# A change to a kernel

A Trainium2 kernel in Tile for eight cores. Each change is traced through the code before it is run; then its result is given, and at the end why.

## The inputs

From the reference program:

~~~python
kernel_name = 'mk_prb_d1_jaxref_r4_d312bd'
~~~

The reference program's inputs, by name, type and shape, before any split over the cores:

~~~text
L0_attn_x: bfloat16 [8, 1024, 256]
L0_attn_Wq: bfloat16 [256, 256]
L0_attn_Wk: bfloat16 [256, 256]
L0_attn_Wv: bfloat16 [256, 256]
L0_attn_Wo: bfloat16 [256, 256]
L0_ffn_col_emb: bfloat16 [16, 256]
L0_ffn_gate_w1: bfloat16 [256, 128]
L0_ffn_gate_b1: bfloat16 [128]
L0_ffn_gate_w2: bfloat16 [128, 16]
L0_ffn_gate_b2: bfloat16 [16]
L0_ffn_W_cols: bfloat16 [16, 256, 64]
L0_ffn_b_cols: bfloat16 [16, 64]
L0_ffn_proj_w: bfloat16 [1024, 256]
L0_ffn_proj_b: bfloat16 [256]
L0_ffn_ln_g: bfloat16 [256]
L0_ffn_ln_b: bfloat16 [256]
~~~

## The kernel

This version passes the check below.

~~~python
import numpy as np
import concourse.bass as bass
from concourse import mybir
from concourse.libnrt import (
    PhysicalAddress,
    get_dma_mask_from_physical,
    logical_to_physical_core_id,
)
BF = mybir.dt.bfloat16
F32 = mybir.dt.float32
F16 = mybir.dt.float16
AF = mybir.ActivationFunctionType
OP = mybir.AluOpType
AX = mybir.AxisListType
ET = mybir.EngineType
SHIFT = 40.0
SUM_LO = 1e-32
SUM_HI = 1e35
def input_shard_spec():
    return {"L0_attn_x": (("core_a", "core_b", "hbm"), None, None)}
def _rope_tables():
    inv = 1.0 / 10000.0 ** (np.arange(0, 16, 2, dtype=np.float64) / 16)
    ang = np.outer(np.arange(1024, dtype=np.float64), inv)
    full = np.concatenate([ang, ang], axis=1).T
    full = np.tile(full, (8, 1))
    return np.stack([np.cos(full), np.sin(full)], axis=1).astype(np.float16)
def _ident_rot():
    import ml_dtypes
    m = np.zeros((128, 256), np.float32)
    m[:, :128] = np.eye(128)
    for p in range(128):
        i = p % 16
        if i < 8:
            m[p + 8, 128 + p] = -1.0
        else:
            m[p - 8, 128 + p] = 1.0
    return m.astype(ml_dtypes.bfloat16)
def _masks():
    m = np.zeros((128, 10), np.float32)
    for p in range(128):
        m[p, (p // 16) % 2] = 1.0
        m[p, 2 + p // 16] = 1.0
    return m
def _steps():
    steps = []
    for g in range(2):
        for m in range(2):
            for kb in range(6):
                steps.append(("A", 2 * g + m, [(0, g, m, 1, kb, max(4, kb), 8 - max(4, kb))]))
            steps.append(("A", 2 * g + m, [(0, g, m, 1, 6, 6, 2), (256, g, m, 1, 7, 7, 1)]))
    for g in range(2):
        for m in range(2):
            steps.append(("B", 4 + g, [(0, g, m, 1, 0, 2, 2), (256, g, m, 1, 1, 2, 2)]))
            steps.append(("B", 4 + g, [(0, g, m, 1, 2, 2, 2), (256, g, m, 1, 3, 3, 1)]))
    steps.append(("D", 6, [(0, 0, 0, 2, 0, 0, 1), (256, 1, 0, 2, 0, 0, 1)]))
    for g in range(2):
        steps.append(("C", 7 + g, [(0, g, 0, 2, 0, 1, 1), (256, g, 0, 2, 1, 1, 1)]))
    return steps
def kernel(tc, ins, outs):
    nc = tc.nc
    out = outs[0]
    I = {k[3:]: v for k, v in ins.items()}
    x = I["attn_x"]
    cs_d = nc.inline_tensor(_rope_tables())
    ir_d = nc.inline_tensor(_ident_rot())
    mk_d = nc.inline_tensor(_masks())
    with (
        tc.sbuf_pool(name="cst", bufs=1) as P1,
        tc.sbuf_pool(name="wk", bufs=3) as P2,
        tc.sbuf_pool(name="pp", bufs=6) as PP,
        tc.psum_pool(name="big", bufs=3) as PB,
        tc.psum_pool(name="av", bufs=1) as PA,
        tc.psum_pool(name="misc", bufs=1) as PM,
    ):
        def sb(shape, dt, name):
            return P1.tile(shape, dt, name=name)
        xs = sb([128, 8, 256], BF, "xs")
        xv = x[0].rearrange("(t p) d -> p t d", p=128)
        ir = sb([128, 256], BF, "ir")
        W = {n: sb([128, 2, 256], BF, n) for n in ("Wq", "Wk", "Wv", "Wo")}
        Wc = sb([128, 2, 16, 64], BF, "Wc")
        wcv = I["ffn_W_cols"][:, :, :].rearrange("c (k p) n -> k p c n", p=128)
        gw1 = sb([128, 2, 128], BF, "gw1")
        b1 = sb([128, 1], BF, "b1")
        bc8 = sb([8, 128], BF, "bc8")
        cs = sb([128, 2, 1024], F16, "cs")
        mk = sb([128, 10], F32, "mk")
        gw2 = sb([128, 16], BF, "gw2")
        ce = sb([16, 256], BF, "ce")
        gb2 = sb([128, 16], BF, "gb2")
        pw = sb([128, 8, 256], BF, "pw")
        bcs = {n: sb([128, 256], BF, n) for n in ("proj_b", "ln_g", "ln_b")}
        def kp(n):
            return I[n][:, :].rearrange("(k p) d -> p k d", p=128)
        nc.sync.dma_start(out=xs[:, 0:4, :], in_=xv[:, 0:4, :])
        nc.sync.dma_start(out=xs[:, 4:8, :], in_=xv[:, 4:8, :])
        nc.gpsimd.dma_start(out=ir[:], in_=ir_d[:, :])
        nc.sync.dma_start(out=W["Wk"][:], in_=kp("attn_Wk"))
        nc.gpsimd.dma_start(out=ce[:], in_=I["ffn_col_emb"][:, :])
        nc.gpsimd.dma_start(out=bc8[:], in_=I["ffn_b_cols"][:, :].rearrange("(j c) n -> j (c n)", c=2))
        nc.gpsimd.dma_start(out=b1[:], in_=I["ffn_gate_b1"][:].unsqueeze(1))
        nc.gpsimd.dma_start(out=mk[:], in_=mk_d[:, :])
        nc.sync.dma_start(out=W["Wq"][:], in_=kp("attn_Wq"))
        nc.sync.dma_start(out=gw1[:], in_=kp("ffn_gate_w1"))
        nc.sync.dma_start(out=Wc[:, 0], in_=wcv[0])
        nc.sync.dma_start(out=Wc[:, 1], in_=wcv[1])
        nc.sync.dma_start(out=cs[:], in_=cs_d[:, :, :])
        nc.sync.dma_start(out=W["Wv"][:], in_=kp("attn_Wv"))
        nc.sync.dma_start(out=W["Wo"][:], in_=kp("attn_Wo"))
        nc.sync.dma_start(out=gw2[:], in_=I["ffn_gate_w2"][:, :])
        nc.sync.dma_start(out=gb2[:], in_=I["ffn_gate_b2"][:].partition_broadcast(128))
        nc.sync.dma_start(out=pw[:], in_=I["ffn_proj_w"][:, :].rearrange("(j p) d -> p j d", p=128))
        for n in ("proj_b", "ln_g", "ln_b"):
            nc.sync.dma_start(out=bcs[n][:], in_=I["ffn_" + n][:].partition_broadcast(128))
        ident = ir[:, 0:128]
        eps = sb([128, 1], F32, "eps")
        nc.vector.memset(eps[:], 1e-5)
        wz = sb([128, 512], BF, "wz")
        nc.vector.memset(wz[:], 0.0)
        va = sb([128, 8, 16, 32], BF, "va")
        nc.gpsimd.memset(va[:], 1.0)
        rank16 = sb([128, 16], F32, "rank16")
        nc.gpsimd.iota(rank16[:], pattern=[[-1, 16]], base=16, channel_multiplier=0, allow_small_or_imprecise_dtypes=True)
        st = sb([128, 8, 6], F32, "st")
        mv = sb([128, 8, 2], F32, "mv")
        rstd = sb([128, 8], F32, "rstd")
        xn = sb([128, 8, 256], BF, "xn")
        xnT = sb([128, 2, 1024], BF, "xnT")
        WT = {n: sb([128, 2, 2, 2, 128], BF, n + "T") for n in ("Wq", "Wk")}
        bcT = sb([128, 8], F32, "bcT")
        hT = sb([128, 1024], BF, "hT")
        ge = sb([128, 8, 1024], BF, "ge")
        kT = sb([128, 2, 1024], BF, "kT")
        qm = sb([128, 2, 2, 1024], BF, "qm")
        junk = sb([128, 256], F32, "junk")
        sums = sb([128, 2, 2], F32, "sums")
        msq = sb([128, 2], F32, "msq")
        nmr = sb([128, 8], F32, "nmr")
        def act_stats(t):
            i = t - 6
            nc.scalar.activation(junk[:], xs[:, t, :], AF.Square, accum_out=sums[:, 1, i:i + 1])
            nc.scalar.activation(junk[:], xs[:, t, :], AF.Identity, accum_out=sums[:, 0, i:i + 1])
        def norm(t):
            nc.vector.tensor_scalar(xn[:, t, :], xs[:, t, :], mv[:, t, 0:1], rstd[:, t:t + 1], OP.subtract, OP.mult)
        def norm_act(t):
            nc.scalar.activation(xn[:, t, :], xs[:, t, :], AF.Identity, bias=nmr[:, t:t + 1], scale=rstd[:, t:t + 1])
        def xn_tr(hf, pool, tag):
            tp = pool.tile([128, 2, 512], BF, name="tp", tag=tag)
            for t in range(4):
                for k in range(2):
                    nc.tensor.transpose(tp[:, k, t * 128:(t + 1) * 128], xn[:, 4 * hf + t, k * 128:(k + 1) * 128], ident)
            tps.append(tp)
        def xn_cp(hf):
            nc.vector.tensor_copy(out=xnT[:, :, 512 * hf:512 * hf + 512], in_=tps[hf][:])
        tps = []
        wps = {}
        def wt(n):
            ps = PB.tile([128, 2, 2, 256], F32, name="wps", tag="big")
            for ki in range(2):
                for do in range(2):
                    nc.tensor.matmul(ps[:, ki, do, :], W[n][:, do, ki * 128:(ki + 1) * 128], ir[:], start=(do == 0), stop=True, skip_group_check=True)
            wps[n] = ps
        def wt_cp(n, eng):
            dst = WT[n][:].rearrange("p a b c d -> p (a b c d)")
            src = wps[n][:].rearrange("p a b c -> p (a b c)")
            if eng is nc.scalar:
                nc.scalar.activation(dst, src, AF.Copy)
            else:
                nc.vector.tensor_copy(out=dst, in_=src)
        def half_mm(dst, w_of_k, c):
            for k in range(2):
                nc.tensor.matmul(dst, w_of_k(k), xnT[:, k, c * 512:(c + 1) * 512], start=(k == 0), stop=(k == 1))
        def rope(n, g, c0, w=512, pool=PB, tag="big"):
            pa = pool.tile([128, 2, w], F32, name="pa", tag=tag)
            cc = slice(c0, c0 + w)
            for r in range(2):
                for k in range(2):
                    first = k == 0 and (w == 512 or r == 0)
                    nc.tensor.matmul(pa[:, r, :], WT[n][:, k, g, r, :], xnT[:, k, cc], start=first, stop=True, skip_group_check=True)
            t1 = P2.tile([128, 2, w], BF, name="t1", tag="t1")
            nc.vector.tensor_tensor(t1[:], pa[:], cs[:, :, cc], OP.mult)
            if n == "Wk":
                nc.vector.tensor_tensor(kT[:, g, cc], t1[:, 0, :], t1[:, 1, :], OP.add)
            else:
                qr = P2.tile([128, w], BF, name="qr", tag="qr")
                nc.vector.tensor_tensor(qr[:], t1[:, 0, :], t1[:, 1, :], OP.add)
                for m in range(2):
                    nc.vector.tensor_scalar(qm[:, g, m, cc], qr[:], mk[:, m:m + 1], None, OP.mult)
        def rope_q(n, g, quarter):
            rope(n, g, 256 * quarter, 256, PM, "misc")
        def gelu_col(j):
            pc = PB.tile([128, 2, 512], F32, name="pc", tag="big")
            for c in range(2):
                half_mm(pc[:, c, :], lambda k: Wc[:, k, 2 * j:2 * j + 2, :].rearrange("p c n -> p (c n)"), c)
            nc.scalar.activation(ge[:, j, :], pc[:].rearrange("p a b -> p (a b)"), AF.Gelu, bias=bcT[:, j:j + 1])
        f = sb([128, 8, 256], F32, "f")
        xT = sb([128, 2, 1024], BF, "xT")
        chT = sb([128, 2, 2, 16], BF, "chT")
        L = sb([128, 8, 16], F32, "L")
        fs = sb([128, 8], F32, "fs")
        wts = sb([128, 8, 16], BF, "wts")
        wT = sb([16, 1024], BF, "wT")
        wbc = sb([128, 8, 1024], BF, "wbc")
        xpb = sb([128, 8, 256], BF, "xpb")
        xlb = sb([128, 8, 256], BF, "xlb")
        wd = nc.dram_tensor("w_bounce", [16, 1024], BF)
        VOT = sb([128, 2, 2, 256], BF, "VOT")
        sq = sb([16, 256], F32, "sq")
        ss = sb([16, 1], F32, "ss")
        rn = sb([16, 1], F32, "rn")
        c1 = sb([16, 256], F32, "c1")
        sm = sb([16, 1], F32, "sm")
        hi = sb([16, 2, 256], BF, "hi")
        fst = sb([128, 8], F32, "fst")
        def bg_v(t2, pool=PM, tag="misc"):
            pv = pool.tile([128, 2, 256], F32, name="pv", tag=tag)
            for t in range(2):
                tt = 2 * t2 + t
                for k in range(2):
                    nc.tensor.matmul(pv[:, t, :], xnT[:, k, tt * 128:(tt + 1) * 128], VOT[:, 0, k, :], start=(t == 0 and k == 0), stop=True, skip_group_check=True)
            for t in range(2):
                dst = va[:, 2 * t2 + t].rearrange("p (c m) (f d) -> p c (m f) d", m=2, d=16)[:, :, 0:4:3, :]
                nc.vector.tensor_copy(out=dst, in_=pv[:, t].rearrange("p (c m d) -> p c m d", m=2, d=16))
        def bg_x(hf, pool=PM, tag="misc"):
            tp = pool.tile([128, 2, 512], BF, name="tp2", tag=tag)
            for t in range(4):
                for k in range(2):
                    nc.tensor.transpose(tp[:, k, t * 128:(t + 1) * 128], xs[:, 4 * hf + t, k * 128:(k + 1) * 128], ident)
            nc.vector.tensor_copy(out=xT[:, :, 512 * hf:512 * hf + 512], in_=tp[:])
        def bg_ce(pool, tag):
            tp = pool.tile([128, 2, 2, 16], BF, name="tpc", tag=tag)
            for k in range(2):
                for a in range(2):
                    nc.tensor.transpose(tp[:, k, a, :], hi[:, a, k * 128:(k + 1) * 128], ident[0:16, 0:16])
            nc.vector.tensor_copy(out=chT[:], in_=tp[:])
        def ce_prep():
            nc.vector.tensor_scalar(rn[:], rn[:], 1e-12, None, OP.max)
            nc.vector.reciprocal(out=rn[:], in_=rn[:])
            nc.vector.tensor_scalar(c1[:], ce[:], rn[:], None, OP.mult)
            nc.vector.tensor_reduce(out=sm[:], in_=c1[:], axis=AX.X, op=OP.add)
            nc.vector.tensor_scalar(sm[:], sm[:], 1.0 / 256, None, OP.mult)
            nc.vector.tensor_scalar(c1[:], c1[:], sm[:], None, OP.subtract)
            nc.vector.tensor_copy(out=hi[:, 0, :], in_=c1[:])
            nc.vector.tensor_tensor(hi[:, 1, :], c1[:], hi[:, 0, :], OP.subtract)
            nc.vector.tensor_tensor(fst[:], fst[:], rstd[:], OP.mult)
            nc.vector.tensor_scalar(fst[:], fst[:], 1e-12, None, OP.max)
            nc.vector.reciprocal(out=fst[:], in_=fst[:])
            nc.vector.tensor_tensor(fs[:], fst[:], rstd[:], OP.mult)
        pro = tc.manual_schedule(engines={ET.PE, ET.Activation, ET.DVE})
        pro.__enter__()
        nc.scalar.preload_act_table_set("sqrt_and_others")
        wp = PB.tile([128, 2, 512], F32, name="wp", tag="big")
        for i in range(8):
            nc.tensor.matmul(wp[:, i % 2, :], wz[:, 0:128], wz[:], start=True, stop=True)
        wt("Wk")
        wt("Wq")
        for t in range(6):
            nc.vector.bn_stats(out=st[:, t, :], in_=xs[:, t, :])
            if t:
                nc.vector.bn_aggr(out=mv[:, t - 1, :], in_=st[:, t - 1, :])
        nc.vector.bn_aggr(out=mv[:, 5, :], in_=st[:, 5, :])
        act_stats(6)
        act_stats(7)
        nc.vector.tensor_scalar(mv[:, 6:8, 0], sums[:, 0, :], 1.0 / 256, None, OP.mult)
        nc.vector.tensor_tensor(msq[:], mv[:, 6:8, 0], mv[:, 6:8, 0], OP.mult)
        nc.vector.scalar_tensor_tensor(mv[:, 6:8, 1], sums[:, 1, :], 1.0 / 256, msq[:], OP.mult, OP.subtract)
        nc.scalar.activation(rstd[:], mv[:, :, 1], AF.Sqrt, bias=eps[:])
        nc.vector.reciprocal(out=rstd[:], in_=rstd[:])
        nc.vector.scalar_tensor_tensor(nmr[:, 6:8], mv[:, 6:8, 0], -1.0, rstd[:, 6:8], OP.mult, OP.mult)
        for t in range(6):
            norm(t)
        for t in range(6, 8):
            nc.gpsimd.tensor_scalar(xn[:, t, :], xs[:, t, :], rstd[:, t:t + 1], nmr[:, t:t + 1], OP.mult, OP.add)
        nc.scalar.activation(fst[:], mv[:, :, 1], AF.Sqrt, scale=256.0)
        nc.scalar.activation(junk[0:16, :], ce[:], AF.Square, accum_out=ss[:])
        nc.scalar.activation(rn[:], ss[:], AF.Sqrt)
        nc.scalar.preload_act_table_set("gelu_and_others")
        for i in range(3):
            nc.tensor.matmul(wp[:, i % 2, :], wz[:, 0:128], wz[:], start=True, stop=True)
        xn_tr(0, PM, "misc")
        xn_cp(0)
        xn_tr(1, PA, "av")
        wt_cp("Wk", nc.scalar)
        xn_cp(1)
        wt_cp("Wq", nc.scalar)
        hps = PB.tile([128, 2, 512], F32, name="hps", tag="big")
        half_mm(hps[:, 0, :], lambda k: gw1[:, k, :], 0)
        half_mm(hps[:, 1, :], lambda k: gw1[:, k, :], 1)
        pt = PM.tile([128, 8], BF, name="pt", tag="misc")
        nc.tensor.transpose(pt[:], bc8[:], ident[0:8, 0:8])
        nc.vector.tensor_copy(out=bcT[:], in_=pt[:])
        nc.scalar.activation(hT[:], hps[:].rearrange("p a b -> p (a b)"), AF.Gelu, bias=b1[:])
        gelu_col(0)
        rope("Wk", 0, 0)
        gelu_col(1)
        rope("Wq", 0, 512)
        ce_prep()
        for j in range(2, 8):
            gelu_col(j)
            if j == 7:
                vo = PM.tile([128, 2, 2, 2, 128], BF, name="vo", tag="misc")
                for a, n in enumerate(("Wv", "Wo")):
                    for ki in range(2):
                        for do in range(2):
                            nc.tensor.transpose(vo[:, a, ki, do, :], W[n][:, do, ki * 128:(ki + 1) * 128], ident)
                nc.vector.tensor_copy(out=VOT[:].rearrange("p a b c -> p (a b c)"), in_=vo[:].rearrange("p a b c d -> p (a b c d)"))
        bg_ce(PA, "av")
        bg_v(0, PA, "av")
        bg_v(1)
        pre = nc.scalar.preload_act_table_set("natural_log_exp_and_others")
        pro.__exit__(None, None, None)
        aft = tc.issue_after(pre.ins)
        aft.__enter__()
        gl = sb([128, 8, 16], F32, "gl")
        mx = sb([128, 8], F32, "mx")
        ex = sb([128, 8, 16], F32, "ex")
        eq = sb([128, 8, 16], F32, "eq")
        mr = sb([128, 8], F32, "mr")
        se = sb([128, 8], F32, "se")
        b3 = lambda a: a.unsqueeze(1).to_broadcast([128, 8, 16])
        b8 = lambda a: a.unsqueeze(2).to_broadcast([128, 8, 16])
        pgs = []
        def gate_a(part):
            if part == 0:
                pgs.append(PM.tile([128, 8, 32], F32, name="pg", tag="misc"))
            pg = pgs[0]
            first = part == 0
            for t in range(4 * part, 4 * part + 4):
                tt = slice(t * 128, (t + 1) * 128)
                nc.tensor.matmul(pg[:, t, 16:32], hT[:, tt], gw2[:], start=first, stop=True, skip_group_check=True)
                first = False
                for k in range(2):
                    for a in range(2):
                        nc.tensor.matmul(pg[:, t, 0:16], xT[:, k, tt], chT[:, k, a, :], start=False, stop=True, skip_group_check=True)
            if part == 0:
                return
            nc.vector.tensor_tensor(gl[:], pg[:, :, 16:32], b3(gb2[:]), OP.add)
            nc.vector.tensor_tensor(L[:], pg[:, :, 0:16], b8(fs[:]), OP.mult)
            nc.vector.tensor_scalar(gl[:], gl[:], -43.0, None, OP.max)
        def gate_a2():
            nc.scalar.activation(gl[:], gl[:], AF.Exp, scale=-1.0)
            nc.scalar.activation(gl[:], gl[:], AF.Ln, bias=1.0)
            nc.scalar.activation(gl[:], gl[:], AF.Exp, scale=-1.0)
        def gate_b():
            nc.vector.tensor_tensor(L[:], L[:], gl[:], OP.add)
            nc.vector.tensor_reduce(out=mx[:], in_=L[:], axis=AX.X, op=OP.max)
            nc.vector.tensor_tensor(L[:], L[:], b8(mx[:]), OP.subtract)
            nc.vector.scalar_tensor_tensor(eq[:], L[:], 0.0, b3(rank16[:]), OP.is_ge, OP.mult)
            nc.vector.tensor_reduce(out=mr[:], in_=eq[:], axis=AX.X, op=OP.max)
            nc.vector.tensor_tensor(eq[:], eq[:], b8(mr[:]), OP.is_ge)
        def gate_b2():
            nc.scalar.activation(ex[:], L[:], AF.Exp)
        def gate_c():
            nc.vector.tensor_reduce(out=se[:], in_=ex[:], axis=AX.X, op=OP.add)
            nc.vector.reciprocal(out=se[:], in_=se[:])
            nc.vector.tensor_tensor(wts[:], eq[:], b8(se[:]), OP.mult)
        def bg_w():
            tp = PM.tile([16, 1024], BF, name="tpw", tag="misc")
            for t in range(8):
                nc.tensor.transpose(tp[:, t * 128:(t + 1) * 128], wts[:, t, :], ident)
            nc.vector.tensor_copy(out=wT[:], in_=tp[:])
            nc.sync.dma_start(out=wd[:, :], in_=wT[:])
            for h in (1, 0):
                ts = slice(512 * h, 512 * h + 512)
                for c2 in range(2):
                    nc.sync.dma_start(
                        out=wbc[64 * c2:64 * c2 + 64, :, ts],
                        in_=wd[:, ts].rearrange("(j c) t -> c j t", c=2)[c2].partition_broadcast(64),
                    )
        def bg_comb(h, q):
            ts = slice(512 * h, 512 * h + 512)
            js = slice(2 * q, 2 * q + 2)
            nc.vector.tensor_tensor(ge[:, js, ts], ge[:, js, ts], wbc[:, js, ts], OP.mult)
        def bg_pre(t):
            nc.gpsimd.tensor_tensor(xpb[:, t, :], xn[:, t, :], bcs["proj_b"][:], OP.add)
            nc.gpsimd.tensor_tensor(xlb[:, t, :], xs[:, t, :], bcs["ln_b"][:], OP.add)
        pys = {}
        def bg_y(t, half):
            if half == 0:
                pys[t] = [PM.tile([128, 256], F32, name="py", tag="misc")]
            py = pys[t][0]
            for j in range(4 * half, 4 * half + 4):
                nc.tensor.matmul(py[:], ge[:, j, t * 128:(t + 1) * 128], pw[:, j, :], start=(j == 0), stop=(j == 7))
            if half == 0:
                return
            y = P2.tile([128, 256], F32, name="y", tag="y")
            nc.vector.tensor_tensor(y[:], py[:], xpb[:, t, :], OP.add)
            s6 = P2.tile([128, 6], F32, name="s6", tag="s6")
            m2 = P2.tile([128, 2], F32, name="m2", tag="m2")
            r2 = P2.tile([128, 1], F32, name="r2", tag="r2")
            nc.vector.bn_stats(out=s6[:], in_=y[:])
            nc.vector.bn_aggr(out=m2[:], in_=s6[:])
            pys[t] = (y, m2, r2)
        def bg_r(t):
            y, m2, r2 = pys[t]
            nc.scalar.activation(r2[:], m2[:, 1:2], AF.Ln, bias=eps[:])
            nc.scalar.activation(r2[:], r2[:], AF.Exp, scale=-0.5)
        def bg_z(t):
            y, m2, r2 = pys[t]
            z = P2.tile([128, 256], BF, name="z", tag="z")
            nc.vector.tensor_scalar(z[:], y[:], m2[:, 0:1], r2[:], OP.subtract, OP.mult)
            nc.vector.tensor_tensor(z[:], z[:], bcs["ln_g"][:], OP.mult)
            nc.vector.tensor_tensor(f[:, t, :], z[:], xlb[:, t, :], OP.add)
        oT = {}
        ck = sb([128, 2, 5, 2], F32, "ck")
        amx = sb([128, 2, 512], BF, "amx")
        amn = sb([128, 2, 512], BF, "amn")
        nc.gpsimd.memset(amx[:], 1.0)
        nc.gpsimd.memset(amn[:], 1.0)
        cmx = sb([128, 2], F32, "cmx")
        cmn = sb([128, 2], F32, "cmn")
        okb = sb([128, 1], BF, "okb")
        one = sb([128, 16], BF, "one")
        nc.vector.memset(one[:], 1.0)
        flag = sb([16, 16], F32, "flag")
        flags = sb([16, 8, 16], F32, "flags")
        bad = sb([1, 1], mybir.dt.int32, "bad")
        steps = _steps()
        avt = {}
        Ps = {}
        def do_scores(b):
            _, _, items = steps[b]
            for half in range(2):
                sc = PB.tile([128, 2, 512], F32, name="sc", tag="big")
                P = PP.tile([128, 2, 512], BF, name="P", tag="P")
                Ps[b, half] = (sc, P)
                for n, (off, g, m0, nm, kb, qb0, nqb) in enumerate(items):
                    for c in range(2):
                        i = 2 * half + c
                        pr = slice(32 * i, 32 * i + 32)
                        nc.tensor.matmul(
                            sc[:, c, off:off + 128 * nqb * nm],
                            kT[pr, g, kb * 128:(kb + 1) * 128],
                            qm[pr, g, m0:m0 + nm, qb0 * 128:(qb0 + nqb) * 128],
                            start=(n == 0), stop=True, skip_group_check=True,
                            tile_position=(32 * i, 0),
                        )
            w = max(off + 128 * nqb * nm for (off, g, m0, nm, kb, qb0, nqb) in items)
            for half in range(2):
                sc, P = Ps[b, half]
                nc.scalar.activation(P[:, :, 0:w], sc[:, :, 0:w], AF.Exp, bias=-SHIFT, scale=0.25)
                diag = [it for it in items if it[4] == it[5]]
                if len(diag) == 2 and diag[1][0] == 256 and diag[0][3] == 2:
                    diag = [(0, 0, 0, 4, 0, 0, 1)]
                for (off, g, m0, nm, kb, qb0, nqb) in diag:
                    blk = P[:, :, off:off + 128 * nm].rearrange("p b (h q) -> p b h q", h=nm)
                    nc.gpsimd.affine_select(blk, blk, pattern=[[0, 2], [0, nm], [1, 128]], compare_op=OP.is_ge, fill=0.0, base=0, channel_multiplier=-1)
        def cols(name, m, c, w=128):
            return {"A": slice(c, c + w), "B": slice(256 * m + c, 256 * m + c + w), "C": slice(128 * m, 128 * m + 128), "D": slice(256 * m + c, 256 * m + c + w)}[name]
        def do_av(b):
            name, grp, items = steps[b]
            first = b == 0 or steps[b - 1][1] != grp
            if first:
                pool, tag = (PB, "big") if grp in (6, 8) else (PA, "av")
                avt[grp] = pool.tile([128, 256 if name == "C" else 512], F32, name="avp", tag=tag)
            av = avt[grp]
            for (off, g, m0, nm, kb, qb0, nqb) in items:
                for m in range(m0, m0 + nm):
                    w = 128 * nqb
                    src = off + w * (m - m0)
                    dst = cols(name, m, {"A": 128 * (qb0 - 4), "B": 128 * (qb0 - 2), "C": 0, "D": 128 * g}[name], w)
                    for i in range(4):
                        nc.tensor.matmul(
                            av[32 * i:32 * i + 32, dst],
                            va[:, kb, 8 * g + 2 * i + m, :],
                            Ps[b, i // 2][1][:, i % 2, src:src + w],
                            start=first, stop=True, skip_group_check=True,
                            tile_position=(0, 32 * i),
                        )
                    first = False
            if b == len(steps) - 1 or steps[b + 1][1] != grp:
                w = av.shape[1]
                rc = P2.tile([128, w], BF, name="rc", tag="rc")
                nc.vector.tensor_scalar(rc[:], av[:], 1e-36, None, OP.max)
                parts = [(items[0][2], slice(0, 512))] if name == "A" else [(m, slice(m * w // 2, (m + 1) * w // 2)) for m in range(2)]
                avt[grp] = (av, rc, parts)
        def widen(grp):
            _, rc, parts = avt[grp]
            for m, c in parts:
                n = c.stop - c.start
                nc.vector.tensor_tensor(amx[:, m, 0:n], amx[:, m, 0:n], rc[:, c], OP.max)
                nc.vector.tensor_tensor(amn[:, m, 0:n], amn[:, m, 0:n], rc[:, c], OP.min)
        def extremes(grp):
            if grp == 4:
                hi_, lo_ = amx[:], amn[:]
            else:
                hi_ = lo_ = avt[grp][1][:].rearrange("p (m c) -> p m c", m=2)
            nc.vector.tensor_reduce(out=ck[:, :, grp - 4, 0], in_=hi_, axis=AX.X, op=OP.max)
            nc.vector.tensor_reduce(out=ck[:, :, grp - 4, 1], in_=lo_, axis=AX.X, op=OP.min)
        def norm(grp):
            av, rc, parts = avt[grp]
            Rs = P1.tile(list(av.shape), BF, name="Rs", tag="Rs")
            rf = P1.tile(list(av.shape), F32, name="rf", tag="rf")
            nc.vector.stream_shuffle(Rs[:], rc[:], [(p + 16) % 32 for p in range(32)])
            nc.vector.reciprocal(out=rf[:], in_=Rs[:])
            oT[grp] = sb(list(av.shape), BF, f"oT{grp}")
            for m, c in parts:
                nc.vector.scalar_tensor_tensor(oT[grp][:, c], av[:, c], mk[:, m:m + 1], rf[:, c], OP.mult, OP.mult)
        PIECES = {"A0": (4, 5), "A1": (6, 7), "B": (2, 3), "C": (1,), "D": (0,)}
        ovw = out[:, :, :].rearrange("r (t p) d -> p t r d", p=128)
        land = {n: sb([128, 8, len(ts), 256], BF, "land" + n) for n, ts in PIECES.items()}
        resp = {n: sb([128, len(ts), 256], BF, "res" + n) for n, ts in PIECES.items()}
        pos = {}
        def fin2(n, pool=PM, tag="misc", gs=(0, 1)):
            ts = PIECES[n]
            name = n[0]
            if 0 in gs:
                pos[n] = pool.tile([128, len(ts), 256], F32, name="po", tag=tag)
            po = pos[n]
            for i, t in enumerate(ts):
                for g in gs:
                    for m in range(2):
                        src, c = {"A": (2 * g + m, 128 * (t - 4)), "B": (4 + g, 128 * (t - 2)), "C": (7 + g, 0), "D": (6, 128 * g)}[name]
                        nc.tensor.matmul(po[:, i, :], oT[src][:, cols(name, m, c)], VOT[:, 1, g, :], start=(i == 0 and g == 0 and m == 0), stop=True, skip_group_check=True)
            if 1 in gs:
                nc.vector.tensor_tensor(resp[n][:], po[:], f[:, ts[0]:ts[-1] + 1, :], OP.add)
        def send(n):
            ts = PIECES[n]
            sem = cc.sems[list(PIECES).index(n)]
            for arm in tc.SwitchCoreId([ET.Pool, ET.SP]):
                rank = arm.logical % 8
                base = arm.logical - rank
                def phys(r):
                    return logical_to_physical_core_id(base + r, arm.node_id_4, trn_type="TRN2")
                def mask(r):
                    return get_dma_mask_from_physical(phys(r), phys(0))
                if rank != 0:
                    pa = PhysicalAddress.from_phys(phys(0), node_id=arm.node_id_4)
                    cc.remote_dma(
                        land[n][:, rank], resp[n][:],
                        remote_sem=sem, pid=pa.pnc, routing_id=pa.rid, dma_engine_mask=mask(rank),
                    )
                else:
                    nc.sync.dma_start(out=ovw[:, ts[0]:ts[-1] + 1, 0, :], in_=resp[n][:])
                    cc.wait_entry_barrier(synchronizes=[land[n][:]])
                    cnt = sum(bin(mask(r)).count("1") for r in range(1, 8))
                    cc.wait_inc(sem, cnt, acquire=[land[n][:]])
                    for i, t in enumerate(ts):
                        nc.sync.dma_start(out=ovw[:, t, 1:8, :], in_=land[n][:, 1:8, i, :])
        def check_sums():
            nc.vector.tensor_reduce(out=cmx[:], in_=ck[:, :, :, 0], axis=AX.X, op=OP.max)
            nc.vector.tensor_reduce(out=cmn[:], in_=ck[:, :, :, 1], axis=AX.X, op=OP.min)
            nc.vector.tensor_scalar(cmx[:], cmx[:], SUM_HI, None, OP.is_le)
            nc.vector.scalar_tensor_tensor(cmx[:], cmn[:], SUM_LO, cmx[:], OP.is_ge, OP.mult)
            nc.vector.tensor_tensor(cmx[:, 0:1], cmx[:, 0:1], mk[:, 1:2], OP.mult)
            nc.vector.scalar_tensor_tensor(okb[:], cmx[:, 1:2], mk[:, 0:1], cmx[:, 0:1], OP.mult, OP.add)
            pf = PB.tile([16, 16], F32, name="pf", tag="big")
            nc.tensor.matmul(pf[:], one[:], okb[:].to_broadcast([128, 16]), start=True, stop=True)
            nc.vector.tensor_copy(out=flag[:], in_=pf[:])
        def share_flag():
            sem = cc.sems[len(PIECES)]
            inc = cc.remote_dma_broadcast_einops(flags[:], flag[:], remote_sem=sem, repeat="R p f -> S p R f")
            cc.wait_inc(sem, inc, acquire=[flags[:]])
        def exact():
            neg = ge[:, 0, :]
            pb = ge[:, 1, :]
            pt2 = ge[:, 2, :].rearrange("p (k q) -> p k q", k=8)
            res = ge[:, 4:6, :].rearrange("p a (t d) -> p (a t) d", d=256)
            with tc.sbuf_pool(name="exact", bufs=1) as PE1:
                key = cs[:, 0, :]
                nc.gpsimd.iota(key, pattern=[[1, 1024]], base=0, channel_multiplier=-1, allow_small_or_imprecise_dtypes=True)
                thr = PE1.tile([128, 1], F32, name="thr")
                nc.vector.memset(thr[:], 0.0)
                ve = PE1.tile([128, 8, 17], BF, name="ve")
                nc.vector.memset(ve[:], 1.0)
                with tc.For_i(0, 8, 1) as t:
                    nc.vector.tensor_scalar(neg, key, thr[:], -1e30, OP.is_gt, OP.mult)
                    nc.vector.tensor_scalar(thr[:], thr[:], 128.0, None, OP.add)
                    qx = ge[:, 6, 0:256].rearrange("p (g q) -> p g q", g=2)
                    nc.vector.tensor_tensor(qx, qm[:, :, 0, bass.ds(t * 128, 128)], qm[:, :, 1, bass.ds(t * 128, 128)], OP.add)
                    ot = PE1.tile([128, 256], BF, name="ot")
                    with tc.For_i(0, 2, 1) as g:
                        kg = ge[:, 3, :]
                        nc.vector.tensor_copy(out=kg, in_=kT[:, bass.ds(g, 1), :].rearrange("p g k -> p (g k)"))
                        with tc.For_i(0, 4, 1) as i, tc.For_i(0, 2, 1) as m01:
                            qe = PE1.tile([128, 128], BF, name="qe")
                            nc.vector.tensor_scalar(qe[:], qx[:, bass.ds(g, 1), :].rearrange("p g q -> p (g q)"), mk[:, bass.ds(i * 2 + m01 + 2, 1)], None, OP.mult)
                            nc.vector.tensor_copy(out=ve[:, :, 0:16], in_=va[:].rearrange("p k h d -> p k (h d)")[:, :, bass.ds(g * 256 + i * 64 + m01 * 48, 16)])
                            sc = PB.tile([128, 1024], F32, name="xsc", tag="big")
                            for c in range(2):
                                nc.tensor.matmul(sc[:, 512 * c:512 * c + 512], qe[:], kg[:, 512 * c:512 * c + 512], start=True, stop=True)
                            sm = PE1.tile([128, 1024], F32, name="sm")
                            nc.vector.tensor_tensor(sm[:], sc[:], neg, OP.add)
                            m = PE1.tile([128, 1], F32, name="m")
                            nc.vector.tensor_reduce(out=m[:], in_=sm[:], axis=AX.X, op=OP.max)
                            nc.vector.tensor_scalar(m[:], m[:], -0.25, None, OP.mult)
                            nc.scalar.activation(pb, sm[:], AF.Exp, bias=m[:], scale=0.25)
                            tp = PM.tile([128, 8, 128], BF, name="xtp", tag="misc")
                            for kb in range(8):
                                nc.tensor.transpose(tp[:, kb, :], pb[:, 128 * kb:128 * kb + 128], ident)
                            nc.vector.tensor_copy(out=pt2, in_=tp[:])
                            av = PA.tile([128, 17], F32, name="xav", tag="av")
                            for kb in range(8):
                                nc.tensor.matmul(av[:], pt2[:, kb, :], ve[:, kb, :], start=(kb == 0), stop=(kb == 7))
                            nc.vector.reciprocal(out=m[:], in_=av[:, 16:17])
                            nc.vector.tensor_scalar(ot[:, bass.ds(g * 128 + i * 32 + m01 * 16, 16)], av[:, 0:16], m[:], None, OP.mult)
                    tp2 = PM.tile([128, 2, 128], BF, name="xto", tag="misc")
                    for k in range(2):
                        nc.tensor.transpose(tp2[:, k, :], ot[:, k * 128:(k + 1) * 128], ident)
                    oT2 = PE1.tile([128, 2, 128], BF, name="oT2")
                    nc.vector.tensor_copy(out=oT2[:], in_=tp2[:])
                    po = PA.tile([128, 256], F32, name="xpo", tag="av")
                    for k in range(2):
                        nc.tensor.matmul(po[:], oT2[:, k, :], VOT[:, 1, k, :], start=(k == 0), stop=(k == 1))
                    nc.vector.tensor_tensor(res[:, bass.ds(t, 1), :].rearrange("p t d -> p (t d)"), po[:], f[:, bass.ds(t, 1), :].rearrange("p t d -> p (t d)"), OP.add)
            with tc.collective(replica_groups=[list(range(8))], shared_outs=[land[n][:] for n in PIECES], sems=len(PIECES)) as c2:
                for n, sem in zip(PIECES, c2.sems):
                    ts = PIECES[n]
                    inc = c2.remote_dma_broadcast_einops(
                        land[n][:].rearrange("p r t d -> p r (t d)"), res[:, ts[0]:ts[-1] + 1, :].rearrange("p t d -> p (t d)"),
                        remote_sem=sem, repeat="R p f -> S p R f",
                    )
                    c2.wait_inc(sem, inc, acquire=[land[n][:]])
                    for i, t in enumerate(ts):
                        nc.sync.dma_start(out=ovw[:, t], in_=land[n][:, :, i, :])
        slots = {}
        def at(b, fn, *args):
            slots.setdefault(b, []).append((fn, args))
        at(0, bg_x, 0, PA, "av")
        at(0, rope_q, "Wk", 0, 2)
        at(1, bg_x, 1, PA, "av")
        at(1, rope_q, "Wk", 0, 3)
        at(2, bg_v, 2)
        at(3, gate_a, 0)
        at(3, gate_a, 1)
        at(4, bg_v, 3)
        at(4, gate_a2)
        at(5, rope_q, "Wk", 1, 0)
        at(5, gate_b)
        at(6, rope_q, "Wk", 1, 1)
        at(6, gate_b2)
        at(7, rope_q, "Wq", 1, 2)
        at(7, gate_c)
        at(8, norm, 0)
        at(9, bg_w)
        at(10, rope_q, "Wq", 1, 3)
        at(11, rope_q, "Wk", 1, 2)
        at(12, rope_q, "Wk", 1, 3)
        at(13, rope_q, "Wq", 0, 1)
        at(14, rope_q, "Wq", 1, 0)
        at(15, norm, 1)
        for t in range(8):
            at(6 + t, bg_pre, t)
        for i in range(4):
            at(14 + i // 2, bg_comb, 1, i)
            at(16 + i, bg_comb, 0, i)
        for t, a in ((4, 16), (5, 17), (6, 18), (7, 19), (2, 21), (3, 23), (1, 24), (0, 26)):
            at(a, bg_y, t, 0)
            at(a, bg_y, t, 1)
            at(a + 1, bg_r, t)
            at(a + 2, bg_z, t)
        at(20, rope_q, "Wq", 1, 1)
        at(22, norm, 2)
        at(25, rope_q, "Wq", 0, 0)
        at(29, norm, 3)
        at(30, fin2, "A0")
        at(30, send, "A0")
        at(31, fin2, "A1")
        at(31, send, "A1")
        at(33, norm, 4)
        for grp, b in enumerate((10, 20, 27, 32, 34)):
            at(b, widen, grp)
        at(35, extremes, 4)
        N = len(steps)
        with tc.collective(replica_groups=[list(range(8))], shared_outs=[land[n][:] for n in PIECES] + [flags[:]], sems=len(PIECES) + 1) as cc, tc.manual_schedule(engines={ET.PE, ET.Activation, ET.DVE}):
            for b in range(N):
                do_scores(b)
                if 2 <= b < N - 1:
                    do_av(b - 2)
                    for fn, args in slots.get(b, ()):
                        fn(*args)
                elif b < 2:
                    for fn, args in slots.get(b, ()):
                        fn(*args)
            norm(5)
            do_av(N - 3)
            fin2("B", PB, "big")
            send("B")
            norm(6)
            do_av(N - 2)
            fin2("D", PB, "big")
            send("D")
            extremes(5)
            extremes(6)
            norm(7)
            do_av(N - 1)
            fin2("C", PB, "big", (0,))
            norm(8)
            fin2("C", gs=(1,))
            extremes(7)
            extremes(8)
            check_sums()
            send("C")
            share_flag()
        aft.__exit__(None, None, None)
        allf = sb([1, 1], F32, "allf")
        nc.vector.tensor_reduce(out=allf[:], in_=flags[0:1, :, 0:1], axis=AX.XY, op=OP.min)
        nc.vector.tensor_scalar(bad[:], allf[:], 127.5, None, OP.is_lt)
        rv = nc.values_load(bad[0:1, 0:1], min_val=0, max_val=1)
        with tc.If(rv > 0):
            exact()
~~~

## The check

Each version is built for the chip and then run in the instruction-level simulator with its race detector on. The run must end, and the outputs must be finite and agree with the reference within bounds. A version can fail by a data race, a semaphore race, a deadlock, NaN or inf, wrong values, a read of memory that it has not written, or a refusal by the build. The simulator fills memory that was never written with NaN and refuses most reads of bytes that still belong to an earlier tile. Tile gives a tile its slot at its first write; tiles of one tag take their slots in the order in which the code first writes them, while other ready work may be reordered; a deadlock over slots is found when the kernel is built.

## Change 1, to the kernel above

~~~diff
--- before.py
+++ after.py
@@ -41,6 +41,12 @@
         m[p, (p // 16) % 2] = 1.0
         m[p, 2 + p // 16] = 1.0
     return m
+def _spread():
+    import ml_dtypes
+    m = np.zeros((128, 2, 128), np.float32)
+    for p in range(128):
+        m[p, 1 - (p // 16) % 2, (p // 32) * 32 + (p + 16) % 32] = 1.0
+    return m.astype(ml_dtypes.bfloat16)
 def _steps():
     steps = []
     for g in range(2):
@@ -64,9 +70,11 @@
     cs_d = nc.inline_tensor(_rope_tables())
     ir_d = nc.inline_tensor(_ident_rot())
     mk_d = nc.inline_tensor(_masks())
+    pm_d = nc.inline_tensor(_spread())
     with (
         tc.sbuf_pool(name="cst", bufs=1) as P1,
         tc.sbuf_pool(name="wk", bufs=3) as P2,
+        tc.sbuf_pool(name="nm", bufs=2) as P3,
         tc.sbuf_pool(name="pp", bufs=6) as PP,
         tc.psum_pool(name="big", bufs=3) as PB,
         tc.psum_pool(name="av", bufs=1) as PA,
@@ -86,6 +94,7 @@
         cs = sb([128, 2, 1024], F16, "cs")
         mk = sb([128, 10], F32, "mk")
         gw2 = sb([128, 16], BF, "gw2")
+        pm = sb([128, 2, 128], BF, "pm")
         ce = sb([16, 256], BF, "ce")
         gb2 = sb([128, 16], BF, "gb2")
         pw = sb([128, 8, 256], BF, "pw")
@@ -107,6 +116,7 @@
         nc.sync.dma_start(out=cs[:], in_=cs_d[:, :, :])
         nc.sync.dma_start(out=W["Wv"][:], in_=kp("attn_Wv"))
         nc.sync.dma_start(out=W["Wo"][:], in_=kp("attn_Wo"))
+        nc.sync.dma_start(out=pm[:], in_=pm_d[:, :, :])
         nc.sync.dma_start(out=gw2[:], in_=I["ffn_gate_w2"][:, :])
         nc.sync.dma_start(out=gb2[:], in_=I["ffn_gate_b2"][:].partition_broadcast(128))
         nc.sync.dma_start(out=pw[:], in_=I["ffn_proj_w"][:, :].rearrange("(j p) d -> p j d", p=128))
@@ -237,9 +247,9 @@
             nc.vector.tensor_scalar(rn[:], rn[:], 1e-12, None, OP.max)
             nc.vector.reciprocal(out=rn[:], in_=rn[:])
             nc.vector.tensor_scalar(c1[:], ce[:], rn[:], None, OP.mult)
-            nc.vector.tensor_reduce(out=sm[:], in_=c1[:], axis=AX.X, op=OP.add)
-            nc.vector.tensor_scalar(sm[:], sm[:], 1.0 / 256, None, OP.mult)
-            nc.vector.tensor_scalar(c1[:], c1[:], sm[:], None, OP.subtract)
+            nc.vector.tensor_reduce(out=sm, in_=c1[:], axis=AX.X, op=OP.add)
+            nc.vector.tensor_scalar(sm, sm, 1.0 / 256, None, OP.mult)
+            nc.vector.tensor_scalar(c1[:], c1[:], sm, None, OP.subtract)
             nc.vector.tensor_copy(out=hi[:, 0, :], in_=c1[:])
             nc.vector.tensor_tensor(hi[:, 1, :], c1[:], hi[:, 0, :], OP.subtract)
             nc.vector.tensor_tensor(fst[:], fst[:], rstd[:], OP.mult)
@@ -402,6 +412,8 @@
             nc.vector.tensor_tensor(z[:], z[:], bcs["ln_g"][:], OP.mult)
             nc.vector.tensor_tensor(f[:, t, :], z[:], xlb[:, t, :], OP.add)
         oT = {}
+        neg1 = sb([128, 1], F32, "neg1")
+        nc.vector.memset(neg1[:], -1.0)
         ck = sb([128, 2, 5, 2], F32, "ck")
         amx = sb([128, 2, 512], BF, "amx")
         amn = sb([128, 2, 512], BF, "amn")
@@ -451,8 +463,7 @@
             name, grp, items = steps[b]
             first = b == 0 or steps[b - 1][1] != grp
             if first:
-                pool, tag = (PB, "big") if grp in (6, 8) else (PA, "av")
-                avt[grp] = pool.tile([128, 256 if name == "C" else 512], F32, name="avp", tag=tag)
+                avt[grp] = PA.tile([128, 256 if name == "C" else 512], F32, name="avp", tag="av")
             av = avt[grp]
             for (off, g, m0, nm, kb, qb0, nqb) in items:
                 for m in range(m0, m0 + nm):
@@ -471,9 +482,13 @@
             if b == len(steps) - 1 or steps[b + 1][1] != grp:
                 w = av.shape[1]
                 rc = P2.tile([128, w], BF, name="rc", tag="rc")
-                nc.vector.tensor_scalar(rc[:], av[:], 1e-36, None, OP.max)
+                num = P3.tile([128, w], F32, name="num", tag="num")
+                nc.vector.tensor_copy(out=num[:], in_=av[:])
+                rm = P1.tile([128, w], F32, name="rm", tag="rm")
+                nc.gpsimd.tensor_scalar(rm[:], num[:], 1e-36, None, OP.max)
+                nc.gpsimd.tensor_tensor(rc[:], rm[:], neg1[:].to_broadcast([128, w]), OP.pow)
                 parts = [(items[0][2], slice(0, 512))] if name == "A" else [(m, slice(m * w // 2, (m + 1) * w // 2)) for m in range(2)]
-                avt[grp] = (av, rc, parts)
+                avt[grp] = (num, rc, parts)
         def widen(grp):
             _, rc, parts = avt[grp]
             for m, c in parts:
@@ -488,14 +503,12 @@
             nc.vector.tensor_reduce(out=ck[:, :, grp - 4, 0], in_=hi_, axis=AX.X, op=OP.max)
             nc.vector.tensor_reduce(out=ck[:, :, grp - 4, 1], in_=lo_, axis=AX.X, op=OP.min)
         def norm(grp):
-            av, rc, parts = avt[grp]
-            Rs = P1.tile(list(av.shape), BF, name="Rs", tag="Rs")
-            rf = P1.tile(list(av.shape), F32, name="rf", tag="rf")
-            nc.vector.stream_shuffle(Rs[:], rc[:], [(p + 16) % 32 for p in range(32)])
-            nc.vector.reciprocal(out=rf[:], in_=Rs[:])
-            oT[grp] = sb(list(av.shape), BF, f"oT{grp}")
-            for m, c in parts:
-                nc.vector.scalar_tensor_tensor(oT[grp][:, c], av[:, c], mk[:, m:m + 1], rf[:, c], OP.mult, OP.mult)
+            num, rc, parts = avt[grp]
+            R = PM.tile(list(num.shape), F32, name="R", tag="misc")
+            for n, (m, c) in enumerate(parts):
+                nc.tensor.matmul(R[:, c], pm[:, m, :], rc[:, c], start=(n == 0), stop=True, skip_group_check=True)
+            oT[grp] = sb(list(num.shape), BF, f"oT{grp}")
+            nc.vector.tensor_tensor(oT[grp][:], num[:], R[:], OP.mult)
         PIECES = {"A0": (4, 5), "A1": (6, 7), "B": (2, 3), "C": (1,), "D": (0,)}
         ovw = out[:, :, :].rearrange("r (t p) d -> p t r d", p=128)
         land = {n: sb([128, 8, len(ts), 256], BF, "land" + n) for n, ts in PIECES.items()}
@@ -540,8 +553,8 @@
         def check_sums():
             nc.vector.tensor_reduce(out=cmx[:], in_=ck[:, :, :, 0], axis=AX.X, op=OP.max)
             nc.vector.tensor_reduce(out=cmn[:], in_=ck[:, :, :, 1], axis=AX.X, op=OP.min)
-            nc.vector.tensor_scalar(cmx[:], cmx[:], SUM_HI, None, OP.is_le)
-            nc.vector.scalar_tensor_tensor(cmx[:], cmn[:], SUM_LO, cmx[:], OP.is_ge, OP.mult)
+            nc.vector.tensor_scalar(cmx[:], cmx[:], 1.0 / SUM_LO, None, OP.is_le)
+            nc.vector.scalar_tensor_tensor(cmx[:], cmn[:], 1.0 / SUM_HI, cmx[:], OP.is_ge, OP.mult)
             nc.vector.tensor_tensor(cmx[:, 0:1], cmx[:, 0:1], mk[:, 1:2], OP.mult)
             nc.vector.scalar_tensor_tensor(okb[:], cmx[:, 1:2], mk[:, 0:1], cmx[:, 0:1], OP.mult, OP.add)
             pf = PB.tile([16, 16], F32, name="pf", tag="big")
@@ -553,6 +566,7 @@
             cc.wait_inc(sem, inc, acquire=[flags[:]])
         def exact():
             neg = ge[:, 0, :]
+            sm = wbc[:, 0:2, :].rearrange("p a b -> p (a b)").bitcast(F32)
             pb = ge[:, 1, :]
             pt2 = ge[:, 2, :].rearrange("p (k q) -> p k q", k=8)
             res = ge[:, 4:6, :].rearrange("p a (t d) -> p (a t) d", d=256)
@@ -579,12 +593,11 @@
                             sc = PB.tile([128, 1024], F32, name="xsc", tag="big")
                             for c in range(2):
                                 nc.tensor.matmul(sc[:, 512 * c:512 * c + 512], qe[:], kg[:, 512 * c:512 * c + 512], start=True, stop=True)
-                            sm = PE1.tile([128, 1024], F32, name="sm")
-                            nc.vector.tensor_tensor(sm[:], sc[:], neg, OP.add)
+                            nc.vector.tensor_tensor(sm, sc[:], neg, OP.add)
                             m = PE1.tile([128, 1], F32, name="m")
-                            nc.vector.tensor_reduce(out=m[:], in_=sm[:], axis=AX.X, op=OP.max)
+                            nc.vector.tensor_reduce(out=m[:], in_=sm, axis=AX.X, op=OP.max)
                             nc.vector.tensor_scalar(m[:], m[:], -0.25, None, OP.mult)
-                            nc.scalar.activation(pb, sm[:], AF.Exp, bias=m[:], scale=0.25)
+                            nc.scalar.activation(pb, sm, AF.Exp, bias=m[:], scale=0.25)
                             tp = PM.tile([128, 8, 128], BF, name="xtp", tag="misc")
                             for kb in range(8):
                                 nc.tensor.transpose(tp[:, kb, :], pb[:, 128 * kb:128 * kb + 128], ident)
@@ -631,14 +644,14 @@
         at(6, gate_b2)
         at(7, rope_q, "Wq", 1, 2)
         at(7, gate_c)
-        at(8, norm, 0)
-        at(9, bg_w)
+        at(9, norm, 0)
+        at(8, bg_w)
         at(10, rope_q, "Wq", 1, 3)
         at(11, rope_q, "Wk", 1, 2)
         at(12, rope_q, "Wk", 1, 3)
         at(13, rope_q, "Wq", 0, 1)
         at(14, rope_q, "Wq", 1, 0)
-        at(15, norm, 1)
+        at(16, norm, 1)
         for t in range(8):
             at(6 + t, bg_pre, t)
         for i in range(4):
@@ -652,12 +665,12 @@
         at(20, rope_q, "Wq", 1, 1)
         at(22, norm, 2)
         at(25, rope_q, "Wq", 0, 0)
-        at(29, norm, 3)
-        at(30, fin2, "A0")
-        at(30, send, "A0")
-        at(31, fin2, "A1")
-        at(31, send, "A1")
-        at(33, norm, 4)
+        at(30, norm, 3)
+        at(31, fin2, "A0")
+        at(31, send, "A0")
+        at(32, fin2, "A1")
+        at(32, send, "A1")
+        at(34, norm, 4)
         for grp, b in enumerate((10, 20, 27, 32, 34)):
             at(b, widen, grp)
         at(35, extremes, 4)
@@ -672,21 +685,21 @@
                 elif b < 2:
                     for fn, args in slots.get(b, ()):
                         fn(*args)
+            do_av(N - 3)
             norm(5)
-            do_av(N - 3)
             fin2("B", PB, "big")
             send("B")
+            do_av(N - 2)
             norm(6)
-            do_av(N - 2)
             fin2("D", PB, "big")
             send("D")
             extremes(5)
-            extremes(6)
+            do_av(N - 1)
             norm(7)
-            do_av(N - 1)
             fin2("C", PB, "big", (0,))
             norm(8)
             fin2("C", gs=(1,))
+            extremes(6)
             extremes(7)
             extremes(8)
             check_sums()
~~~

### Trace

1. The diff, in order:
   - `_spread()` makes a [128,2,128] bf16 table, `pm_d`. Pool `nm` (bufs=2) is new, and tile `pm` is loaded on sync.
   - `ce_prep` now passes `sm` bare instead of `sm[:]`.
   - `neg1` is memset to -1.
   - `do_av` always takes PA/"av". It copies `av` to `num` (tag num), Pool makes `rm`, and Pool raises it to -1 into `rc`.
   - `norm` becomes a matmul into a PM/"misc" tile `R` and one DVE multiply. Tiles Rs and rf go.
   - The thresholds in `check_sums` are inverted.
   - `exact` takes `sm` as a view of `wbc`.
   - Slots of norm, bg_w, fin2 and send move, and the tail is reordered.

2. Indices. A has 28 steps (0..27, groups 0-3, seven each). B has steps 28..35 (groups 4 and 5, four each), D is 36, C is 37 and 38, so N=39. The loop runs `do_av(b - 2)` for 2<=b<38, up to step 35 at b=37. Group ends fall at b=8, 15, 22, 29, 33 and 37. Norms 0-4 sit at b=9, 16, 22, 30 and 34. At b=22, `do_av(20)` precedes the slot functions. Every norm therefore follows its `num` and `rc`. In the tail, `do_av(36)`, `norm(5)`, `do_av(37)`, `norm(6)`, `do_av(38)`, `norm(7)`, `norm(8)` keep that property.

3. Can `num` with two slots jam? num2 (b=22) needs num0, read at b=9. num3 (29) needs num1, read at 16. num4 (33) needs num2, read at 22. num5 (37) needs num3, read at 30. num6 needs num4, read at 34. num7 in `do_av(37)` needs num5, read by `norm(5)` just before. num8 needs num6, read by `norm(6)` before `do_av(38)`. Each release precedes the request in the fixed DVE order.

4. `rc` has three slots. rc3 (29) needs rc0: norm 9, widen 10. rc4 (33) needs rc1: norm 16, widen 20. rc5 (37) needs rc2: widen 27. rc6 needs rc3: norm 30, widen 32. rc7 needs rc4: norm 34, widen 34. rc8 needs rc5: `norm(5)` and `extremes(5)`, both before `do_av(N - 1)`. The late `extremes(6)`, (7) and (8) read rc6, rc7 and rc8, which are the last three slots and all live. `rm` is written and read by consecutive Pool instructions on the same partitions; its slot's release follows its `rc`.

5. PSUM: big is 3 x 2 banks, av 1, misc 1, making 8. `R` at [128,512] F32 is exactly one bank. At b=9, the earlier misc tile is `tpw` of bg_w at b=8, freed by its DVE copy. `gate_a` 0 and 1 run back to back in b=3, and each `bg_y` pair runs inside one slot, so no misc tile straddles a norm. For C, `po` sits in big while norm(8) takes misc, so those do not collide. The `av` bank frees once `num` is copied, so groups 6 and 8 no longer need big.

6. Does Pool in the path make a cycle? PE in norm waits for Pool `rc`, which waits for DVE `num`, which waits for earlier PE matmuls. Pool's affine_selects wait for scores and Exp issued earlier. `send` blocks of rank 0 may hold Pool until peers' A0 and A1 arrive, but peers produce those from their own data, without rank 0's later pieces. The affine_selects of late steps could already queue behind such a block. It costs delay and closes no loop.

7. Values of `pm`. For p=16 (odd half) the plane is 1-1=0 and the column is 0, so plane 0 sends denominators at 16..31 to outputs 0..15. For p=0 the plane is 1 and the column 16. `va` puts m=0 data at 0..15 and ones at 16..31, and m=1 the other way, so R lands on numerators. The other half gets zero, as `mk` gave before. Can 0 times `rc` become NaN? A negative or tiny numerator clamps to 1e-36, and its power is 1e36, finite in bf16. Products with zero are zero.

8. Matmul flags: group A has one part with start true. The others have two parts on disjoint columns; the first clears the bank's bits and the second overwrites cleared columns, as the PSUM page of the Trainium skill states. All 512 (or 256) columns are written before the DVE read. `tensor_tensor(num, R)` has one PSUM input, which is legal.

9. Pool operands: `num`, `rm`, `neg1` and `rc` are all SBUF, so the rule that GpSimd cannot touch PSUM holds. `OP.pow` in a Pool tensor_tensor is new. The Trainium skill does not say whether that opcode is accepted there. The broadcast form matches `okb[:].to_broadcast`. Rounding the reciprocal to bf16 has about the same relative error as the old rounding of the sum.

10. Check bounds: maxima of 1/s against 1e32 and minima against 1e-35 mirror s>=1e-32 and s<=1e35. Seeds of 1.0 lie inside both. The mask picks denominator partitions as before. A clamped sum gives 1e36 and is flagged.

11. bg_w at b=8 follows gate_c at b=7, and bg_comb starts at 14. fin2 A0 at 31 follows norm(3) at 30; `f` for tiles 4..7 is done by b=21. fin2 B follows norm(5); D uses oT[6]; C with g=0 uses oT[7].

12. Space: the main pools gain 4096 + 2048 + 512 + about 32 and lose 3072, so about +3616 bytes. The exact pool loses 4096, so the peak drops. `wbc[:, 0:2, :]` is 2048 bf16 = 1024 F32, the shape of `sc`. Its last readers, bg_comb, are ordered by Tile, and its first use in `exact` is a write.

13. `ce_prep` uses the outer [16,1] tile, since `exact`'s `sm` is local to that function. A bare tile goes in as out, in_ and a scalar pointer. Bytes and order are unchanged. Only the builder's acceptance is open, and no printed line refuses it.

14. The riskiest new access is the reuse of `rc` by rc8, closed by `extremes(5)` before `do_av(N - 1)`. What remains is a possible build refusal over `OP.pow` on Pool or the bare `sm`. Slots, values and order all close, so the forecast is a pass.

Verdict before the run: it passes the check (chance of passing: 70 in 100).

### Result

The version passed the check.

## Why change 1 passed

A near version deadlocked:

~~~text
concourse.bass_interp.DeadlockException: Deadlock detected!
Tile rc_4015 (needed by I-4020, InstTensorTensor from kernel.py::489) is waiting for a slot of tag 'rc' (without tag= or offset=, a tile's tag is its name) of pool 'nm' (bufs=2); all of that tag's slots are held by rc_3169, rc_3208.
Tile rm_4757 (needed by I-4758, InstTensorScalarPtr from kernel.py::488) is waiting for a slot of tag 'rm' (without tag= or offset=, a tile's tag is its name) of pool 'cst' (bufs=1); all of that tag's slots are held by rm_4018.
If the tiles on a line above must be live at the same time, raise bufs= for their tag or give some of them another tag.
[cut]
~~~

From that version to this one:

~~~diff
--- before.py
+++ after.py
@@ -482,5 +482,5 @@
             if b == len(steps) - 1 or steps[b + 1][1] != grp:
                 w = av.shape[1]
-                rc = P3.tile([128, w], BF, name="rc", tag="rc")
+                rc = P2.tile([128, w], BF, name="rc", tag="rc")
                 num = P3.tile([128, w], F32, name="num", tag="num")
                 nc.vector.tensor_copy(out=num[:], in_=av[:])
@@ -694,4 +694,5 @@
             fin2("D", PB, "big")
             send("D")
+            extremes(5)
             do_av(N - 1)
             norm(7)
@@ -699,5 +700,4 @@
             norm(8)
             fin2("C", gs=(1,))
-            extremes(5)
             extremes(6)
             extremes(7)
~~~

The closest place was the three-slot `rc` tag. The deciding rule, from the message and the Tile text: a new tile of a full tag waits for an earlier one's last read, while the manual schedule fixes DVE order.

With `rc = P2.tile(` there are three slots. rc8 takes rc5's, whose last reader is `extremes(5)`, printed before `do_av(N - 1)`. So rc5, rc6 and rc7 are live together and rc5 goes before rc8 is needed; rc6 and rc7 are read by the late `extremes` calls.

The near version had `P3` (bufs=2) and `extremes(5)` after `norm(8)`. Its message fits: `rc_3169` and `rc_3208` are likely rc5 and rc6, `rc_4015` likely rc7, needed by I-4020 (the `pow`), and `rm_4757` the next group's `rm`, held up by `rm_4018`. rc7 needed rc5 read; `extremes(5)` stood after `norm(7)` and `norm(8)` on DVE, and `norm(7)` needs rc7. That closes a cycle.

By the code both edits are needed. Three slots with late `extremes(5)` would make rc8 wait for rc5 ahead of `norm(8)`; two slots with early `extremes(5)` would make rc8 wait for rc6. Both not run.

The trace in hindsight. The forecast was right. Step 4 decided it, with its last `rc` reuse closed by "`extremes(5)` before `do_av(N - 1)`"; its slot list recounts correctly.

Step 6 is false where it says "`send` blocks of rank 0 may hold Pool until peers' A0 and A1 arrive": `cc.wait_inc(sem, cnt, ...)` executes nothing and holds no engine by default. Later accesses to `land[n]`, such as the output DMAs, wait. Its queueing of `affine_select` behind that wait for the peers' data falls with it.

Steps 9 and 13 left builder acceptance open, of `OP.pow` on Pool and of bare `sm`; the pass settles both for the build and simulator, not for the chip. Step 12's 3616 bytes recounts.

To carry over. When a change adds tiles of a shared tag or moves their last readers in a fixed engine order, list for each new tile which old one it replaces, and check that the old one's last reader stands before anything that needs the new one.
